# Setup phase reworked: first two edge gathers started during setup, weight staging moved into XS, loads divided over separate semaphores and DMA queues

A Trainium2 kernel in raw Bass, reviewed for correctness before it was run.

## The reference

~~~python
import numpy as np
import jax
import jax.numpy as jnp
def _softmax(x, axis=-1):
    return jax.nn.softmax(x, axis=axis)
def _gelu(x):
    return jax.nn.gelu(x, approximate=True)
def _silu(x):
    return jax.nn.silu(x)
def _sigmoid(x):
    return jax.nn.sigmoid(x)
def _layernorm(x, axis=-1, eps=1e-05):
    m = jnp.mean(x, axis=axis, keepdims=True)
    v = jnp.var(x, axis=axis, keepdims=True)
    return (x - m) / jnp.sqrt(v + eps)
def _scatter_add(tgt, idx, src, axis=0):
    return tgt.at[idx].add(src)
def _segment_sum(src, seg, n):
    return jax.ops.segment_sum(src, seg, n)
kernel_name = 'mk_gnn_resnorm_d4_gnn_r64_c579d6'
def setup_inputs(seed: int=0):
    np.random.seed(seed)
    _w = jnp.asarray
    def _rec_inputs():
        import jax
        import jax.numpy as jnp
        _gk = jax.random.key(seed)
        x = -0.000202 + 1 * jax.random.normal(jax.random.fold_in(_gk, 1), (100000, 64), jnp.float32)
        src = jax.random.randint(jax.random.fold_in(_gk, 2), (25000,), 0, 100000, jnp.int32)
        dst = jnp.minimum((100000 * jax.random.uniform(jax.random.fold_in(_gk, 3), (25000,)) ** 2.0).astype(jnp.int32), 99999)
        _o = jnp.argsort(dst, stable=True)
        src = src[_o]
        dst = dst[_o]
        edge_attr_2 = -0.000414295 + 0.999828 * jax.random.normal(jax.random.fold_in(_gk, 12), (25000, 2), jnp.float32)
        return (x, src, dst, edge_attr_2)
    x, src, dst, edge_attr_2 = _rec_inputs()
    def _L0_gnn_setup():
        import jax, jax.numpy as jnp
        import numpy as np
        N_NODES = 100000
        N_EDGES = 15625
        DIM = 64
        key = jax.random.key(seed)
        k1, k2, k3, k4, k5, k6 = jax.random.split(key, 6)
        h = jax.random.normal(k1, (N_NODES, DIM), dtype=jnp.float32)
        proj_cosim = jax.random.normal(k2, (DIM, DIM), dtype=jnp.float32) * np.sqrt(2.0 / DIM)
        W_ffn = jax.random.normal(k3, (DIM, DIM), dtype=jnp.float32) * np.sqrt(1.0 / DIM)
        b_ffn = jax.random.normal(k4, (DIM,), dtype=jnp.float32) * 0.01
        src = jax.random.randint(k5, (N_EDGES,), 0, N_NODES, dtype=jnp.int32)
        dst = jax.random.randint(k6, (N_EDGES,), 0, N_NODES, dtype=jnp.int32)
        return {'h': h, 'proj_cosim': proj_cosim, 'W_ffn': W_ffn, 'b_ffn': b_ffn, 'src': src, 'dst': dst}
    _L0_gnn_all = _L0_gnn_setup()
    _L0_gnn_in = {k: v for k, v in _L0_gnn_all.items() if k in ('proj_cosim', 'W_ffn', 'b_ffn')}
    del _L0_gnn_all
    def _L1_gnn_setup():
        import jax, jax.numpy as jnp
        import numpy as np
        K = 3
        SLOPE = 0.01
        N_NODES = 50000
        N_EDGES = 12500
        D_IN = 64
        D_OUT = 64
        E_DIM = 2
        def _moments(z_e, Wm_list):
            moms = [z_e]
            mu = z_e.mean(axis=0, keepdims=True)
            for k in range(2, K + 1):
                mk = jnp.mean((z_e - mu) ** k, axis=0)
                mk = jnp.sign(mk) * jnp.abs(mk) ** (1.0 / k)
                moms.append(mk @ Wm_list[k - 2].T)
            return moms
        key = jax.random.key(seed)
        ks = jax.random.split(key, 10)
        s = 0.1
        return {'h': jax.random.normal(ks[0], (N_NODES, D_IN), dtype=jnp.float32), 'e': jax.random.normal(ks[1], (N_EDGES, E_DIM), dtype=jnp.float32), 'src': jax.random.randint(ks[2], (N_EDGES,), 0, N_NODES), 'dst': jax.random.randint(ks[3], (N_EDGES,), 0, N_NODES), 'W_fc': jax.random.normal(ks[4], (D_OUT, D_IN), dtype=jnp.float32) * s, 'W_attn': jax.random.normal(ks[5], (1, 2 * D_OUT * K + E_DIM), dtype=jnp.float32) * s, 'W_edge': jax.random.normal(ks[6], (E_DIM, E_DIM), dtype=jnp.float32) * s, 'W_e2n': jax.random.normal(ks[7], (D_OUT, E_DIM), dtype=jnp.float32) * s, 'W_m1': jax.random.normal(ks[8], (D_OUT, D_OUT), dtype=jnp.float32) * s, 'W_m2': jax.random.normal(ks[9], (D_OUT, D_OUT), dtype=jnp.float32) * s}
    _L1_gnn_all = _L1_gnn_setup()
    _L1_gnn_in = {k: v for k, v in _L1_gnn_all.items() if k in ('W_fc', 'W_attn', 'W_edge', 'W_e2n', 'W_m1', 'W_m2')}
    del _L1_gnn_all
    def _L2_gnn_setup():
        import jax, jax.numpy as jnp
        import numpy as np
        DIM = 64
        HEADS = 4
        N_NODES = 50000
        N_EDGES = 12500
        NEG_SLOPE = 0.2
        key = jax.random.key(seed)
        k1, k2, k3, k4, k5 = jax.random.split(key, 5)
        meta_x = jax.random.normal(k1, (N_NODES, DIM), dtype=jnp.float32)
        meta_edge_index = jax.random.randint(k2, (2, N_EDGES), 0, N_NODES, dtype=jnp.int64)
        glorot = float(np.sqrt(2.0 / (DIM + HEADS * DIM)))
        W = jax.random.normal(k3, (DIM, HEADS * DIM), dtype=jnp.float32) * glorot
        att_src = jax.random.normal(k4, (1, HEADS, DIM), dtype=jnp.float32) * glorot
        att_dst = jax.random.normal(k5, (1, HEADS, DIM), dtype=jnp.float32) * glorot
        bias = jnp.zeros((DIM,), dtype=jnp.float32)
        return {'meta_x': meta_x, 'meta_edge_index': meta_edge_index, 'W': W, 'att_src': att_src, 'att_dst': att_dst, 'bias': bias}
    _L2_gnn_all = _L2_gnn_setup()
    _L2_gnn_in = {k: v for k, v in _L2_gnn_all.items() if k in ('W', 'att_src', 'att_dst', 'bias')}
    del _L2_gnn_all
    def _L3_gnn_setup():
        import jax, jax.numpy as jnp
        import numpy as np
        N_NODES = 100000
        N_EDGES = 25000
        IN_CH = 64
        OUT_CH = 64
        key = jax.random.key(seed)
        ks = jax.random.split(key, 6)
        x = jax.random.normal(ks[0], (N_NODES, IN_CH), dtype=jnp.float32)
        edge_index = jax.random.randint(ks[1], (2, N_EDGES), 0, N_NODES, dtype=jnp.int64)
        W1 = jax.random.normal(ks[2], (2 * IN_CH, OUT_CH), dtype=jnp.float32) * (1.0 / np.sqrt(2 * IN_CH))
        b1 = jnp.zeros((OUT_CH,), dtype=jnp.float32)
        W2 = jax.random.normal(ks[3], (OUT_CH, OUT_CH), dtype=jnp.float32) * (1.0 / np.sqrt(OUT_CH))
        b2 = jnp.zeros((OUT_CH,), dtype=jnp.float32)
        return {'x': x, 'edge_index': edge_index, 'W1': W1, 'b1': b1, 'W2': W2, 'b2': b2}
    _L3_gnn_all = _L3_gnn_setup()
    _L3_gnn_in = {k: v for k, v in _L3_gnn_all.items() if k in ('W1', 'b1', 'W2', 'b2')}
    del _L3_gnn_all
    return {'x': x, 'src': src, 'dst': dst, 'edge_attr_2': edge_attr_2, 'L0_gnn_proj_cosim': _L0_gnn_in['proj_cosim'], 'L0_gnn_W_ffn': _L0_gnn_in['W_ffn'], 'L0_gnn_b_ffn': _L0_gnn_in['b_ffn'], 'L1_gnn_W_fc': _L1_gnn_in['W_fc'], 'L1_gnn_W_attn': _L1_gnn_in['W_attn'], 'L1_gnn_W_edge': _L1_gnn_in['W_edge'], 'L1_gnn_W_e2n': _L1_gnn_in['W_e2n'], 'L1_gnn_W_m1': _L1_gnn_in['W_m1'], 'L1_gnn_W_m2': _L1_gnn_in['W_m2'], 'L2_gnn_W': _L2_gnn_in['W'], 'L2_gnn_att_src': _L2_gnn_in['att_src'], 'L2_gnn_att_dst': _L2_gnn_in['att_dst'], 'L2_gnn_bias': _L2_gnn_in['bias'], 'L3_gnn_W1': _L3_gnn_in['W1'], 'L3_gnn_b1': _L3_gnn_in['b1'], 'L3_gnn_W2': _L3_gnn_in['W2'], 'L3_gnn_b2': _L3_gnn_in['b2']}
def reference(x, src, dst, edge_attr_2, L0_gnn_proj_cosim, L0_gnn_W_ffn, L0_gnn_b_ffn, L1_gnn_W_fc, L1_gnn_W_attn, L1_gnn_W_edge, L1_gnn_W_e2n, L1_gnn_W_m1, L1_gnn_W_m2, L2_gnn_W, L2_gnn_att_src, L2_gnn_att_dst, L2_gnn_bias, L3_gnn_W1, L3_gnn_b1, L3_gnn_W2, L3_gnn_b2):
    import jax
    import jax.numpy as jnp
    def _L0_gnn_ref(h, proj_cosim, W_ffn, b_ffn, src, dst):
        import jax, jax.numpy as jnp
        import numpy as np
        N_NODES = 100000
        N_EDGES = 15625
        DIM = 64
        n_nodes = h.shape[0]
        h_src = h[src]
        h_dst = h[dst]
        scale = jnp.linalg.norm(h_src) * jnp.linalg.norm(h_dst) + 1e-06
        cosim = h_src * h_dst / scale
        cosim = jax.nn.relu(cosim @ proj_cosim)
        gate = jnp.exp(jnp.clip(cosim.sum(-1, keepdims=True), -5.0, 5.0))
        src_diff = jax.ops.segment_sum(h_src - h_dst, dst, num_segments=n_nodes)
        h_diff = jax.ops.segment_sum(src_diff[src] * gate, dst, num_segments=n_nodes)
        out = jax.nn.relu(h_diff @ W_ffn.T + b_ffn)
        return out
    def _L1_gnn_ref(h, e, src, dst, W_fc, W_attn, W_edge, W_e2n, W_m1, W_m2):
        import jax, jax.numpy as jnp
        import numpy as np
        K = 3
        SLOPE = 0.01
        N_NODES = 50000
        N_EDGES = 12500
        D_IN = 64
        D_OUT = 64
        E_DIM = 2
        def _moments(z_e, Wm_list):
            moms = [z_e]
            mu = z_e.mean(axis=0, keepdims=True)
            for k in range(2, K + 1):
                mk = jnp.mean((z_e - mu) ** k, axis=0)
                mk = jnp.sign(mk) * jnp.abs(mk) ** (1.0 / k)
                moms.append(mk @ Wm_list[k - 2].T)
            return moms
        N = h.shape[0]
        D = W_fc.shape[0]
        z = h @ W_fc.T
        z_src = z[src]
        z_dst = z[dst]
        ex = e @ W_edge.T
        wm = [W_m1, W_m2]
        src_m = _moments(z_src, wm)
        dst_m = _moments(z_dst, wm)
        wa = W_attn[0]
        blk = [wa[i * D:(i + 1) * D] for i in range(2 * K)]
        w_e = wa[2 * K * D:]
        a = z_src @ blk[0] + z_dst @ blk[K] + ex @ w_e
        for k in range(1, K):
            a = a + src_m[k] @ blk[k] + dst_m[k] @ blk[K + k]
        att = jnp.where(a > 0, a, SLOPE * a)
        m = jax.ops.segment_max(att, dst, num_segments=N)
        expv = jnp.exp(att - m[dst])
        denom = jax.ops.segment_sum(expv, dst, num_segments=N)
        w = expv / denom[dst]
        ez = ex @ W_e2n.T
        msg = w[:, None] * (z_src + ez)
        return jax.ops.segment_sum(msg, dst, num_segments=N)
    def _L2_gnn_ref(meta_x, meta_edge_index, W, att_src, att_dst, bias):
        import jax, jax.numpy as jnp
        import numpy as np
        DIM = 64
        HEADS = 4
        N_NODES = 50000
        N_EDGES = 12500
        NEG_SLOPE = 0.2
        N = meta_x.shape[0]
        loops = jnp.arange(N, dtype=meta_edge_index.dtype)
        edge = jnp.concatenate([meta_edge_index, jnp.stack([loops, loops])], axis=1)
        src, dst = (edge[0], edge[1])
        x = (meta_x @ W).reshape(N, HEADS, DIM)
        a_src = jnp.sum(x * att_src, axis=-1)
        a_dst = jnp.sum(x * att_dst, axis=-1)
        logits = a_src[src] + a_dst[dst]
        logits = jax.nn.leaky_relu(logits, NEG_SLOPE)
        seg_max = jax.ops.segment_max(logits, dst, num_segments=N)
        ex = jnp.exp(logits - seg_max[dst])
        seg_sum = jax.ops.segment_sum(ex, dst, num_segments=N)
        alpha = ex / (seg_sum[dst] + 1e-16)
        msg = x[src] * alpha[:, :, None]
        out = jax.ops.segment_sum(msg, dst, num_segments=N)
        return out.mean(axis=1) + bias
    def _L3_gnn_ref(x, edge_index, W1, b1, W2, b2):
        import jax, jax.numpy as jnp
        import numpy as np
        N_NODES = 100000
        N_EDGES = 25000
        IN_CH = 64
        OUT_CH = 64
        src = edge_index[0]
        dst = edge_index[1]
        x_i = x[dst]
        x_j = x[src]
        edge_features = jnp.concatenate([x_i, x_j - x_i], axis=-1)
        h = jax.nn.relu(edge_features @ W1 + b1)
        edge_messages = h @ W2 + b2
        out = jax.ops.segment_max(edge_messages, dst, num_segments=x.shape[0])
        return jnp.where(jnp.isfinite(out), out, jnp.zeros_like(out))
    edge_index = jnp.stack([src, dst])
    x = _layernorm(x + _L0_gnn_ref(x, L0_gnn_proj_cosim, L0_gnn_W_ffn, L0_gnn_b_ffn, src, dst), axis=-1)
    x = _layernorm(x + _L1_gnn_ref(x, edge_attr_2, src, dst, L1_gnn_W_fc, L1_gnn_W_attn, L1_gnn_W_edge, L1_gnn_W_e2n, L1_gnn_W_m1, L1_gnn_W_m2), axis=-1)
    x = _layernorm(x + _L2_gnn_ref(x, edge_index, L2_gnn_W, L2_gnn_att_src, L2_gnn_att_dst, L2_gnn_bias), axis=-1)
    x = _layernorm(x + _L3_gnn_ref(x, edge_index, L3_gnn_W1, L3_gnn_b1, L3_gnn_W2, L3_gnn_b2), axis=-1)
    return x
_drawn_inputs = setup_inputs
def setup_inputs(seed=0):
    import zlib
    import numpy as np
    out = dict(_drawn_inputs(seed))
    spreads = {'L2_gnn_bias': (0.0, 0.1), 'L3_gnn_b1': (0.0, 0.31), 'L3_gnn_b2': (0.0, 0.1)}
    factors = {'edge_attr_2': 8.0,
     'L0_gnn_proj_cosim': 64.0,
     'L0_gnn_b_ffn': 8.0,
     'L1_gnn_W_attn': 3.453,
     'L1_gnn_W_edge': 8.0,
     'L1_gnn_W_e2n': 8.0,
     'L1_gnn_W_m1': 51.824,
     'L1_gnn_W_m2': 64.0,
     'L2_gnn_att_src': 3.618,
     'L2_gnn_att_dst': 21.873}
    for name, (base, spread) in spreads.items():
        noise = np.random.default_rng([zlib.crc32(name.encode()), seed]).standard_normal(out[name].shape)
        drawn = base * np.exp(spread * noise) if base else spread * noise
        out[name] = jnp.asarray(drawn.astype(out[name].dtype))
    for name, factor in factors.items():
        out[name] = (out[name] * factor).astype(out[name].dtype)
    return out
~~~

## The kernel before

This version passed the check below.

Parts that the change does not touch are left out, as marked.

~~~python
import numpy as np
from contextlib import ExitStack
from functools import partial
import concourse.bass as bass
from concourse import mybir
N, D, E = 100000, 64, 25000
SE = 1024
NS = (E + SE - 1) // SE
EP = NS * SE
LASTC = E - (NS - 1) * SE
HW = 512
NG = N // SE
RC = EP // 128
HEADS = 4
EPS = 1e-5
BIG = 3e38
FMAX = 3.4028234663852886e38
PARTS = 3
FAR = 1 << 20
F32, I32, U8, BF16 = mybir.dt.float32, mybir.dt.int32, mybir.dt.uint8, mybir.dt.bfloat16
A = mybir.AluOpType
ACT = mybir.ActivationFunctionType
AX = mybir.AxisListType.X
# ... lines 24 to 97 left out
def build(nc, a, out):
    ctx = ExitStack()
    with ctx:
        def sb(name, shape, dt=F32):
            return ctx.enter_context(nc.sbuf_tensor(name, shape, dt))
        def dram(name, shape, dt=F32):
            return nc.dram_tensor(name, shape, dt, kind="Internal").ap()
        class Sems:
            def __init__(self, prefix):
                self.prefix, self.made = prefix, {}
            def __call__(self, name):
                if name not in self.made:
                    self.made[name] = nc.alloc_semaphore(name=self.prefix + name)
# ... lines 111 to 119 left out
        XD = sb("XD", [128, NS * HW])
        XS = sb("XS", [128, NS * HW])
        SAME = sb("SAME", [128, NS * HW], U8)
        MORE = sb("MORE", [128, NS * HW], U8)
# ... lines 124 to 129 left out
        GA = sb("GA", [128, 2, HW])
        GB = sb("GB", [128, 2, HW])
# ... lines 132 to 138 left out
        NW = 9
        work = sb("work", [128, 2 * NW * HW])
        W = [[work[:, (par * NW + i) * HW:(par * NW + i + 1) * HW] for i in range(NW)] for par in range(2)]
        wk = W[0]
        XN = sb("XN", [128, 2, HW])
# ... lines 144 to 165 left out
        XNS = [XN[:, par, :] for par in range(2)]
        SMALL = [small[:, par, :] for par in range(2)]
        P = [ctx.enter_context(nc.psum_tensor(f"P{i}", [128, HW], F32)) for i in range(8)]
        BN = [[P[4 * par][:, :], P[4 * par + 2][:, :], P[4 * par + 3][:, :]] for par in range(2)]
        bff, relub, bias2, b1, b2, eps_t, eps_2 = (vec[:, i:i + 1] for i in (0, 1, 2, 4, 5, 6, 7))
        SRC = [XN[:, :, :].rearrange("p a c -> p (a c)").bitcast(I32), src_wide[:, :]]
        spread = sb("spread", [PARTS * 2 * HEADS, (HEADS + 1) * 128], BF16)
        spread_g = lambda g: spread[:, g * 128:(g + 1) * 128]
        spread_all = spread[0:2 * PARTS, HEADS * 128:(HEADS + 1) * 128]
        weight_rows = [GA[0:PARTS * 2 * HEADS, par, 0:HW // 2].bitcast(BF16) for par in range(2)]
        bias_row = sb("bias_row", [128, D])
        inv_scale, mu_s, mu_d, shift = (vec[:, i:i + 1] for i in range(8, 12))
        grad = sb("grad", [128, 4])
        row_same = sb("row_same", [128, RC])
        row_more = sb("row_more", [128, RC])
        row_neg = sb("row_neg", [128, RC])
        row_last = sb("row_last", [128, RC])
        ends = sb("ends", [128, 2 * HEADS])
        carry = cols[0:HEADS, 0, 0:512].bitcast(F32)
        carry_in = sb("carry_in", [128, HEADS])
        S = Sems("su_")
        wl = GA[:, :, :].rearrange("p a c -> p (a c)")
        wl2 = GB[:, :, :].rearrange("p a c -> p (a c)")
        Wsb, Att, Wfc_n, Blk, Wed, We2, Wm, Asum = (wl[:, 0:256], wl[:, 256:768], wl[0:64, 768:896], wl[0:64, 900:906],
                                                    wl[0:2, 908:910], wl2[0:2, 0:64], wl2[:, 64:192], wl2[:, 192:320])
        Wmn = work[0:64, 2048:2304].rearrange("p (k c) -> p k c", k=2)
        W1a, IW, CW, we_t, Pr = wl2[:, 320:448], wl2[:, 448:576], wl2[:, 576:704], wl[0:2, 912:913], wl2[:, 704:960]
        sml = small[:, 0, :]
        before, grow, rest = XS[:, 0:RC].bitcast(I32), XS[:, 256:256 + RC], XS[:, 512:512 + RC]
        with nc.Block() as block:
            blocks = [(proj, "proj"), (wffn, "wffnT"), (wfc, "wfcT"), (w1s, "w1b"), (w2, "w2"), (W1a, "w1a")]
            loads = [0]
            @block.sync
            def _(sp):
                def ld(dst, src):
                    sp.dma_start(dst, src).then_inc(S("load"), 16)
                    loads[0] += 16
                sp.wait_ge(S("zero"), 1)
                for h in range(2):
                    lo, hi = h * 64, h * 64 + 64
                    for t, name in blocks:
                        ld(t[lo:hi, lo:hi], a[name])
                    for k in range(HEADS):
                        ld(wh[k][lo:hi, lo:hi], a["w2l"][:, k * D:(k + 1) * D])
                    ld(Wsb[lo:hi, :], a["w2l"])
                    for i, name in enumerate(["b_ffn", "bias2", "b1", "b2"]):
                        ld(vec[lo:hi, (0, 2, 4, 5)[i]:(0, 2, 4, 5)[i] + 1], a[name].rearrange("(p o) -> p o", o=1))
                    ld(Wfc_n[:, h * 64:h * 64 + 64], a["wfc"])
                ld(Att, a["att"].rearrange("(o c) -> o c", o=1).to_broadcast([128, 512]))
                ld(bias_row[:, :], a["bias2"].rearrange("(o c) -> o c", o=1).to_broadcast([128, D]))
                ld(Blk, a["blkT"])
                ld(Wed, a["wedge"])
                ld(We2, a["we2nT"])
                ld(we_t, a["we"])
                for k in range(2):
                    for h in range(2):
                        ld(Wmn[:, k, h * 64:h * 64 + 64], a[f"wm{k + 1}"])
                for k, (t, off) in enumerate([(row_same, 0), (row_neg, 1), (row_more, 2)]):
                    ld(t[:, :].bitcast(I32), a["dst_pad"][off:off + EP].rearrange("(p c) -> p c", p=128))
                ld(before[1:128, :], a["dst_pad"][1:1 + 127 * RC].rearrange("(p c) -> p c", c=RC))
                for i, t in enumerate([ident, center, total, fold, ones]):
                    ld(t[:, :], a["const"][:, i * 128:(i + 1) * 128])
                ld(work[0:PARTS * 2 * HEADS, 2560:2560 + (HEADS + 1) * 128], a["spread"])
                ld(src_i[:, :], a["src_l"])
                ld(dst_i[:, :], a["dst_l"])
                ld(seg_i[:, :], a["next_l"])
                sp.wait_ge(S("load"), loads[0])
                sp.sem_inc(S("loaded"), 1)
                sp.wait_ge(S("fill"), 1)
                sp.dma_start(table[0][EP:2 * EP, :].rearrange("(p c) f -> p (c f)", p=128), XD[:, :]).then_inc(S("init"), 16)
                sp.wait_ge(S("init"), 16)
            @block.gpsimd
            def _(pool):
                pool.iota(row_i[:, :].rearrange("p (s j) -> p s j", j=8), [[SE, NS], [1, 8]], base=0,
                          channel_multiplier=8).then_inc(S("iota"), 1)
                pool.memset(XD[:, :], 0.0).then_inc(S("fill"), 1)
            @block.vector
            def _(dve):
                step = [0]
                def link(ins):
                    step[0] += 1
                    ins.then_inc(S("dve"), 1)
                    dve.wait_ge(S("dve"), step[0])
                for t in [proj, wffn, wfc, w1s, w2, eprj, *wh]:
                    dve.memset(t[:, :], 0.0)
                for t in [one_l, two_l, car]:
                    dve.memset(t[:, :], 0.0)
                dve.memset(stat[:, :, :], 0.0)
                dve.memset(W1a, 0.0)
                dve.memset(before, 0)
                dve.memset(eps_2, EPS * EPS)
                dve.memset(unit_row[:, :], 1.0)
                dve.memset(step_up[:, 0, RC:RC + 1], 1.0)
                dve.memset(step_up[:, 1, RC:RC + 1], 0.0)
                link(dve.memset(eps_t, EPS))
                dve.nop().then_inc(S("zero"), 1)
                dve.wait_ge(S("loaded"), 1)
                dve.wait_ge(S("iota"), 1)
                dve.tensor_copy(spread[:, :], work[0:PARTS * 2 * HEADS, 2560:2560 + (HEADS + 1) * 128])
                link(dve.tensor_tensor(t_i[:, :], dst_i[:, :], seg_i[:, :], A.is_equal))
                link(dve.scalar_tensor_tensor(seg_i[:, :], t_i[:, :], float(FAR), dst_i[:, :], A.mult, A.add))
                link(dve.tensor_scalar(dst_i[:, :], dst_i[:, :], float(N - 1), None, A.min))
                link(dve.tensor_copy(src_f[:, :].rearrange("p (s h q) -> p s h q", h=2, q=4),
                                     src_i[:, :].rearrange("p (s q h) -> p s h q", h=2, q=4)))
                link(dve.tensor_tensor(grow, row_neg[:, :].bitcast(I32), before, A.subtract))
                link(dve.tensor_copy(step_up[:, 0, 0:RC], grow))
                link(dve.tensor_tensor(rest, grow, step_up[:, 0, 0:RC], A.subtract))
                link(dve.tensor_copy(step_up[:, 1, 0:RC], rest))
                link(dve.tensor_copy(first_dst[:, :], row_neg[:, 0:1].bitcast(I32)))
                link(dve.memset(first_dst[0:1, :], -1.0))
                for t in (row_same, row_more):
                    link(dve.tensor_tensor(t[:, :], t[:, :].bitcast(I32), row_neg[:, :].bitcast(I32), A.is_equal))
                link(dve.tensor_scalar(row_neg[:, :], row_same[:, :], -1.0, BIG, A.add, A.mult))
                link(dve.tensor_scalar(row_last[:, :], row_more[:, :], 0.0, None, A.is_equal))
                link(dve.tensor_scalar(relub, bff, 0.0, None, A.max))
                link(dve.tensor_tensor(Asum[:, 0:64], Wsb[:, 0:64], Wsb[:, 64:128], A.add))
                link(dve.tensor_tensor(Asum[:, 64:128], Wsb[:, 128:192], Wsb[:, 192:256], A.add))
                link(dve.memset(Wm, 0.0))
                link(dve.tensor_tensor(Wm[0:64, 0:64], Asum[0:64, 0:64], Asum[0:64, 64:128], A.add))
                link(dve.tensor_tensor(Wm[64:128, 64:128], Asum[64:128, 0:64], Asum[64:128, 64:128], A.add))
                link(dve.scalar_tensor_tensor(IW, Wm, 1.0 / HEADS, ident[:, :], A.mult, A.add))
# ... lines 287 to 297 left out
                link(dve.tensor_tensor(w1d[:, :], W1a, w1s[:, :], A.subtract))
                dve.nop().then_inc(S("folded"), 1)
                dve.wait_ge(S("pe"), 1)
                link(dve.tensor_copy(CW, P[0][:, 0:128]))
# ... lines 302 to 307 left out
                for k in range(2):
                    link(dve.tensor_copy(grad[:, k:k + 3:2], P[3][:, 4 + 2 * k:6 + 2 * k]))
                dve.nop().then_inc(S("cw"), 1)
                dve.wait_ge(S("pe"), 2)
                link(dve.tensor_copy(chain[:, :], P[4][:, 0:128]))
                link(dve.tensor_reduce(red[:, 0:1], bias_row[:, :], AX, A.add))
                link(dve.tensor_scalar(red[:, 1:2], red[:, 0:1], 1.0 / D, None, A.mult))
                link(dve.tensor_scalar(bias_row[:, :], bias_row[:, :], red[:, 1:2], None, A.subtract))
            @block.tensor
            def _(pe):
                pe.wait_ge(S("folded"), 1)
                pe.matmul(P[0][:, 0:128], center[:, :], IW, start=True, stop=True)
                pe.matmul(P[1][:, 0:6], Wfc_n, Blk, start=True, stop=True)
                for h in range(2):
                    pe.matmul(P[2][64 * h:64 * h + 2, 0:64], Wed, We2, start=True, stop=True)
                    pe.matmul(P[2][64 * h:64 * h + 2, 64:65], Wed, we_t, start=True, stop=True)
                for k in range(2):
                    last = pe.matmul(P[3][:, 4 + 2 * k:6 + 2 * k], Wmn[:, k, :], Blk[:, 1 + k:5 + k:3], start=True, stop=True)
                last.then_inc(S("pe"), 1)
                pe.wait_ge(S("cw"), 1)
                pe.transpose(P[5][:, 0:128], CW, ident[:, :]).then_inc(S("pet"), 1)
                pe.wait_ge(S("cwt"), 1)
                pe.matmul(P[4][:, 0:128], wk[0][:, 0:128], center[:, :], start=True, stop=True).then_inc(S("pe"), 1)
            @block.scalar
            def _(act):
                act.wait_ge(S("pet"), 1)
                act.activation(wk[0][:, 0:128], P[5][:, 0:128], ACT.Copy).then_inc(S("cwt"), 1)
        S.done()
        def at(t, s):
            return t[:, bass.ds(s * HW, HW)]
        def rows_of(t, first):
            return t[bass.ds(first, SE), :].rearrange("(p j) f -> p (j f)", p=128)
        def gather_rounds(pool, S, look, table_k):
            for s in range(NS):
                par = s % 2
                pool.wait_ge(S(f"slot_free{par}"), s // 2 + 1)
                for j in range(8):
                    pool.indirect_dma_start(GA[:, par, j * D:(j + 1) * D], None, table_k,
                                            bass.IndirectOffsetOnAxis(ap=look[:, s * 8 + j:s * 8 + j + 1], axis=0)
                                            ).then_inc(S(f"gathered{par}"), 16)
        def transpose4(pe, dst, src):
            for q in range(4):
                ins = pe.transpose(dst[:, q * 128:(q + 1) * 128], src[:, q * 128:(q + 1) * 128], ident[:, :])
            return ins
# ... lines 352 to 410 left out
        BACK = [W[0][5], W[1][5]]
        def pass_back(dve, S, run=None):
# ... lines 413 to 416 left out
            def body(s, par, k, n):
                dve.wait_ge(S(f"back_free{par}"), k)
                settle(dve, S("settled"))
                B = BACK[par]
                for h in (1, 0):
                    lo, hi = 64 * h, 64 * h + 64
                    other = slice(64 - lo, 128 - lo)
                    x, more = (at(t, (NS - 1) - s)[lo:hi, :] for t in (XD, MORE))
                    dve.tensor_tensor_scan(B[lo:hi, ::-1], more, x, car[lo:hi, :], A.mult, A.add).then_inc(S(f"back{h}"), 1)
                    dve.wait_ge(S(f"back{h}"), n)
                    dve.tensor_copy(car[other, :], B[lo:hi, 0:1]).then_inc(S(f"back_carry{h}"), 1)
                    dve.wait_ge(S(f"back_carry{h}"), n)
            if run is None:
# ... lines 430 to 449 left out
        def dense_pe(pe, T, par, k, b):
            VT = W[par][0]
# ... lines 452 to 467 left out
        def biased(dve, T, par, k):
            Y = W[par][2]
# ... lines 470 to 521 left out
        NODES = 2 * NS
# ... lines 523 to 554 left out
        def softmax_rows(block, S, logits, weights, K, slope, own):
            view = lambda i: work[:, i * 1024:i * 1024 + K * RC].rearrange("p (h c) -> p h c", h=K)
            L, T, R, X = (view(i) for i in range(4))
            LO, XO = (g[:, :, :].rearrange("p a c -> p (a c)")[:, 0:K * RC].rearrange("p (h c) -> p h c", h=K) for g in (GA, GB))
# ... lines 559 to 562 left out
            def _(sp):
# ... lines 564 to 568 left out
                for part in range(PARTS):
                    for h in range(K):
                        sp.dma_start(weights[part * K + h, :].rearrange("(p c) -> p c", p=128),
                                     half[part][:, h * RC:(h + 1) * RC]).then_inc(S("store"), 16)
                sp.wait_ge(S("store"), 16 * K * PARTS)
            rounds = [0]
            @block.vector
            def _(dve):
# ... lines 577 to 581 left out
                def scan(src, dst, mask, op0, op1, start, down=False):
# ... lines 583 to 590 left out
                    link(dve.tensor_copy(ends[:, HEADS:HEADS + K], red[:, 0:1].to_broadcast([128, K])))
                    dve.nop().then_inc(S("ends"), 1)
                    dve.wait_ge(S("ends_row"), r)
                    link(dve.tensor_copy(carry[0:K, 0:256], P[0][0:K, 0:256]))
                    link(dve.memset(carry[0:K, 256:385], start))
                    into = carry[0:K, 256:384] if down else carry[0:K, 257:385]
                    link(dve.tensor_tensor_scan(d(into), d(carry[0:K, 128:256]), d(carry[0:K, 0:128]), start, op0, op1))
                    dve.nop().then_inc(S("carry"), 1)
                    dve.wait_ge(S("carry_in"), r)
                    link(dve.tensor_copy(carry_in[:, 0:K], P[1][:, 0:K]))
                    for h in range(K):
                        link(dve.tensor_tensor_scan(d(dst[:, h, :]), d(mask[:, :]), d(src[:, h, :]), carry_in[:, h:h + 1], op0, op1))
                def spread(t, dst):
                    link(dve.tensor_tensor(t, t, all_(row_last), A.mult))
                    scan(t, dst, row_more, A.mult, A.add, 0.0, down=True)
# ... lines 606 to 617 left out
                link(dve.tensor_tensor(L, L, R, A.subtract))
                dve.nop().then_inc(S("shifted"), 1)
                dve.wait_ge(S("exp"), 1 + own)
                scan(X, T, row_same, A.mult, A.add, 0.0)
# ... lines 622 to 628 left out
                for part in range(PARTS):
                    link(dve.tensor_copy(half[part], flat if part == 0 else rest))
                    if part < PARTS - 1:
                        link(dve.tensor_tensor(rest, flat if part == 0 else rest, half[part], A.subtract))
                dve.nop().then_inc(S("weights"), 1)
            @block.scalar
            def _(act):
                act.wait_ge(S("shifted"), 1)
                act.activation(X, L, ACT.Exp).then_inc(S("exp"), 1)
                if own:
                    act.activation(XO, LO, ACT.Exp).then_inc(S("exp"), 1)
            @block.tensor
            def _(pe):
                for r, down in enumerate((False, True, False, True)):
                    pe.wait_ge(S("ends"), r + 1)
                    pe.transpose(P[0][0:K, 0:128], ends[:, 0:K], ident[:, :])
                    pe.transpose(P[0][0:K, 128:256], ends[:, HEADS:HEADS + K], ident[:, :]).then_inc(S("ends_row"), 1)
                    pe.wait_ge(S("carry"), r + 1)
                    src = carry[0:K, 257:385] if down else carry[0:K, 256:384]
                    pe.transpose(P[1][:, 0:K], src, ident[0:K, 0:K]).then_inc(S("carry_in"), 1)
        SA = Sems("a_")
        with nc.Block() as block:
            @block.gpsimd
            def _(pool):
                for s in range(NS):
                    par, k = s % 2, s // 2 + 1
                    pool.wait_ge(SA(f"slot_free{par}"), k)
                    for buf, look in ((GA, src_i), (GB, dst_i)):
                        for j in range(8):
                            pool.indirect_dma_start(buf[:, par, j * D:(j + 1) * D], None, a["x"],
                                                    bass.IndirectOffsetOnAxis(ap=look[:, s * 8 + j:s * 8 + j + 1], axis=0)
                                                    ).then_inc(SA(f"gathered{par}"), 16)
            ends_bank = lambda par, side: P[4 * par + side][:, :]
            block_of = lambda par, q: P[4 * par + q // 2][:, q % 2 * 256:q % 2 * 256 + RC + 1]
            steps = lambda par: W[par][8].bitcast(BF16)
            @block.tensor
            def _(pe):
                for par in range(2):
                    pe.sem_inc(SA(f"slot_free{par}"), 1)
                def edge(T, s, par, k):
                    first = isinstance(k, int) and k == 1
                    yield 0
                    pe.wait_ge(T("gathered"), k * 256)
                    if not first:
                        pe.wait_ge(T("ranked"), 2 * k - 2)
                    transpose4(pe, ends_bank(par, 0), GA[:, par, :])
                    transpose4(pe, ends_bank(par, 1), GB[:, par, :]).then_inc(T("ends_fm"), 1)
                    dense = dense_pe(pe, T, par, k, 2)
                    yield next(dense)
                    for _ in dense:
                        pass
                    pe.wait_ge(T("ends_fm"), k)
                    pe.sem_inc(T("slot_free"), 1)
                    yield 4
                    pe.wait_ge(T("scan1"), k)
                    pe.wait_ge(T("sum_d"), k)
                    transpose4(pe, ends_bank(par, 1), W[par][7]).then_inc(T("x_em"), 1)
                def lookup(T, s, par, k):
# ... lines 687 to 689 left out
                    for h in range(2):
# ... lines 691 to 693 left out
                        for q in range(4):
                            for part in range(2):
                                ins = pe.matmul(block_of(par, q), steps(par)[:, h * HW + q * 128:h * HW + (q + 1) * 128],
                                                step_up[:, part, 0:RC + 1], start=(part == 0), stop=(part == 1))
                        ins.then_inc(T("blocks"), 1)
                pipelined(pe, SA, None, edge, lookup)
            @block.scalar
            def _(act):
                def edge(T, s, par, k):
# ... lines 703 to 709 left out
                    act.activation(W[par][1][0:hi, 0:n_cols], bank[0][0:hi, 0:n_cols], ACT.Square,
                                   accum_out=stat[0:hi, 0, bass.ds(s, 1)]).then_inc(T("sum_s"), 1)
                    act.wait_ge(T("sum_s"), k)
                    act.activation(W[par][1][0:hi, 0:n_cols], bank[1][0:hi, 0:n_cols], ACT.Square,
                                   accum_out=stat[0:hi, 1, bass.ds(s, 1)]).then_inc(T("sum_d"), 1)
                    act.wait_ge(T("sum_d"), k)
                    yield from dense_square(act, T, par, k, 3)
# ... lines 717 to 733 left out
            def _(dve):
# ... lines 735 to 738 left out
                def edge(T, s, par, k):
                    V, F = W[par][8], W[par][7]
# ... lines 741 to 747 left out
                    dve.wait_ge(T("ends"), k)
                    dve.tensor_tensor(V, at(XS, s), at(XD, s), A.subtract).then_inc(T("v"), 1)
                    dve.wait_ge(T("v"), k)
                    seg_scan(dve, T, k, V, F, at(SAME, s), A.mult, A.add)
# ... lines 752 to 769 left out
                def lookup(T, s, par, k):
# ... lines 771 to 775 left out
                    for h in range(2):
                        yield (3, 5)[h]
                        dve.wait_ge(T("blocks"), 2 * k - 1 + h)
                        for pair in range(2):
                            dve.tensor_copy(chunk[:, bass.ds(s * 8 + (h * 4 + pair * 2), 2)], P[4 * par + pair][:, RC:RC + 257:256])
# ... lines 781 to 788 left out
            def _(sp):
# ... lines 790 to 813 left out
                all_stored(sp, SA)
                sp.wait_ge(SA("out_stored0"), 48 * (NS // 2 + 2))
                sp.wait_ge(SA("out_stored1"), 48 * (NS // 2 + 1))
        SA.done()
        SB = Sems("b_")
        with nc.Block() as block:
            @block.vector
            def _(dve):
# ... lines 822 to 826 left out
                link(dve.tensor_reduce(red[:, 0:2], stat[:, 0:2, :], AX, A.add))
                dve.nop().then_inc(SB("sums"), 1)
                place = wk[0][:, 0:RC]
                own_row = wk[0][:, RC:2 * RC]
# ... lines 831 to 864 left out
        with nc.Block() as block:
            @block.gpsimd
            def _(pool):
                gather_rounds(pool, S0, look_i, table[0])
            @block.vector
            def _(dve):
                def gate(T, s, par, k):
                    yield 0
                    dve.tensor_tensor(W[par][0], at(XS, s), at(XD, s), A.mult).then_inc(T("product"), 1)
                    yield 4
                    dve.wait_ge(T("logit"), k)
                    dve.tensor_scalar(W[par][2], P[4 * par + 1][:, :], -5.0, 5.0, A.max, A.min).then_inc(T("clipped"), 1)
                def sums(T, s, par, k):
                    V, F = W[par][8], W[par][7]
# ... lines 879 to 890 left out
            def _(pe):
# ... lines 892 to 901 left out
                def sums(T, s, par, k):
                    bank = P[4 * par][:, :]
                    yield 0
                    pe.wait_ge(T("gathered"), k * 128)
                    transpose4(pe, bank, GA[:, par, :]).then_inc(T("sums_fm"), 1)
                    pe.wait_ge(T("sums_fm"), k)
                    pe.sem_inc(T("slot_free"), 1)
# ... lines 909 to 933 left out
        with nc.Block() as block:
            @block.gpsimd
            def _(pool):
                gather_rounds(pool, S1, look_i, table[1])
            @block.vector
# ... lines 939 to 941 left out
            def _(pe):
# ... lines 943 to 945 left out
                def states(T, s, par, k):
                    yield 3
                    pe.wait_ge(S1(f"gathered{par}"), k * 128)
                    pe.wait_ge(S1(f"fm_kept{par}"), k)
                    transpose4(pe, P[4 * par + 1], GA[:, par, :]).then_inc(S1(f"fm{par}"), 1)
                    pe.wait_ge(S1(f"fm{par}"), k)
                    pe.sem_inc(S1(f"slot_free{par}"), 1)
                nodes_tensor(pe, S1, 0, (2, states))
            @block.scalar
            def _(act):
                def states(T, s, par, k):
# ... lines 957 to 966 left out
                    act.activation(W[par][7][0:hi, 0:c], bank[0:hi, 0:c], ACT.Copy, accum_out=stat[0:hi, 2, bass.ds(s, 1)])
                    act.activation(at(XS, s), bank[:, :], ACT.Copy).then_inc(S1(f"fm_kept{par}"), 1)
                nodes_scalar(act, S1, 0, (2, states))
            @block.sync
# ... lines 971 to 973 left out
        def load_attributes(sp, T, s, par):
            for h in range(2):
                sp.dma_start(W[par][1][64 * h:64 * h + 2, :], a["attr"][:, bass.ds(s * SE + h * HW, HW)]).then_inc(T("eat"), 16)
        def load_weights(sp, T, w, par, s):
            for h in range(2):
                sp.dma_start(weight_rows[par][h:2 * w.shape[0]:2, :], w[:, bass.ds(s * SE + h * HW, HW)]).then_inc(T("weights"), 16)
        S2 = Sems("e_")
        with nc.Block() as block:
            @block.vector
            def _(dve):
# ... lines 984 to 991 left out
                link(dve.tensor_reduce(red[:, 0:2], stat[:, 2:4, :], AX, A.add))
                dve.nop().then_inc(S2("sums"), 1)
                dve.wait_ge(S2("folded"), 1)
                link(dve.tensor_copy(red[:, 2:4], P[0][:, 0:2]))
                dve.nop().then_inc(S2("means"), 1)
                dve.wait_ge(S2("mu"), 1)
                link(dve.tensor_scalar(vec[:, 9:11], P[1][:, 0:2], -1.0 / E, None, A.mult))
                dve.nop().then_inc(S2("mu_ready"), 1)
                def stream(s, par, k):
                    T = of(S2, par)
                    hi, c = (64, LASTC) if isinstance(s, int) else (128, HW)
                    yield 2
                    for side, mu in enumerate((mu_s, mu_d)):
                        dve.wait_ge(T(f"square{side}"), k)
                        dve.scalar_tensor_tensor(W[par][5 + side][0:hi, 0:c], P[4 * par + side][0:hi, 0:c], mu[0:hi, :],
                                                 W[par][3 + side][0:hi, 0:c], A.add, A.mult,
                                                 accum_out=stat[0:hi, 5 + 2 * side, bass.ds(s, 1)]).then_inc(T(f"cube{side}"), 1)
                pairs(dve, stream)
                for par in range(2):
                    dve.wait_ge(S2(f"cube1{par}"), NS // 2 + 1 - par)
                    dve.wait_ge(S2(f"square1{par}"), NS // 2 + 1 - par)
                link(dve.tensor_reduce(red[:, 4:8], stat[:, 4:8, :], AX, A.add))
                dve.nop().then_inc(S2("moment_sums"), 1)
                dve.wait_ge(S2("moments"), 1)
                m = red[:, 8:12]
                link(dve.tensor_scalar(m, P[0][:, 4:8], 1.0 / E, None, A.mult))
                link(dve.scalar_tensor_tensor(red[:, 12:16], m, -1.0, m, A.mult, A.max))
                dve.nop().then_inc(S2("abs"), 1)
                link(dve.tensor_scalar(red[:, 16:20], m, 0.0, None, A.is_gt))
                link(dve.tensor_scalar(red[:, 20:24], m, 0.0, None, A.is_lt))
# ... lines 1022 to 1025 left out
                link(dve.tensor_reduce(red[:, 28:29], red[:, 16:20], AX, A.add))
                dve.nop().then_inc(S2("weighted"), 1)
                dve.wait_ge(S2("shifted"), 1)
                link(dve.tensor_copy(shift, P[0][:, 8:9]))
            @block.gpsimd
            def _(pool):
                pool.memset(small[:, 0, 0:4:2], 0.5).then_inc(S2("exponents"), 1)
                pool.memset(small[:, 0, 1:4:2], 1.0 / 3.0).then_inc(S2("exponents"), 1)
                pool.wait_ge(S2("exponents"), 2)
                pool.wait_ge(S2("abs"), 1)
                pool.tensor_tensor(red[:, 24:28], red[:, 12:16], small[:, 0, 0:4], A.pow).then_inc(S2("root"), 1)
            @block.tensor
            def _(pe):
# ... lines 1039 to 1043 left out
                def stream(s, par, k):
                    T = of(S2, par)
                    bank = [P[4 * par + i] for i in range(3)]
                    yield 0
                    pe.matmul(bank[0][:, :], wfc[:, :], at(XS, s), start=True, stop=True).then_inc(T("z"), 1)
                    pe.matmul(bank[1][:, :], wfc[:, :], at(XD, s), start=True, stop=True).then_inc(T("z"), 1)
                    pe.matmul(bank[2][0:2, :], one_l[:, 0:2], at(XS, s), start=True, stop=False)
# ... lines 1051 to 1064 left out
            def _(act):
                def stream(s, par, k):
                    T = of(S2, par)
# ... lines 1068 to 1070 left out
                    for side, mu in enumerate((mu_s, mu_d)):
                        act.activation(W[par][3 + side][0:hi, 0:c], P[4 * par + side][0:hi, 0:c], ACT.Square, bias=mu[0:hi, :],
                                       accum_out=stat[0:hi, 4 + 2 * side, bass.ds(s, 1)]).then_inc(T(f"square{side}"), 1)
                    yield 2
                    act.wait_ge(T("logit"), k)
# ... lines 1076 to 1079 left out
            def _(sp):
                for par in range(2):
                    sp.sem_inc(S2(f"row_free{par}"), 1)
                def stream(s, par, k):
                    T = of(S2, par)
# ... lines 1085 to 1088 left out
                    sp.wait_ge(T("row"), k)
                    sp.dma_start(logit1_d[bass.ds(s * SE, SE)].rearrange("(a c) -> a c", a=2), W[par][2][0:2, :]).then_inc(T("stored"), 16)
                    yield 5
                    sp.wait_ge(T("stored"), k * 16)
# ... lines 1093 to 1095 left out
        SF = Sems("f_")
# ... lines 1097 to 1100 left out
        with nc.Block() as block:
# ... lines 1102 to 1112 left out
            def _(pe):
                pe.wait_ge(S3("start"), 1)
                def message(T, s, par, k):
# ... lines 1116 to 1118 left out
                    pe.wait_ge(T("weights"), k * 32)
                    pe.matmul(P[4 * par + 1][:, :], spread_all, weight_rows[par][0:2 * PARTS, :], start=True, stop=True).then_inc(T("weights_fm"), 1)
                    pe.matmul(P[4 * par][:, :], eprj[:, :], W[par][1], start=False, stop=True).then_inc(T("message"), 1)
                pipelined(pe, S3, None, message, None, partial(norm_pe, pe), partial(back_pe, pe))
            @block.vector
            def _(dve):
# ... lines 1125 to 1138 left out
                def summed(T, s, par, k):
                    V, F = W[par][8], W[par][7]
# ... lines 1141 to 1154 left out
        with nc.Block() as block:
            @block.gpsimd
            def _(pool):
                gather_rounds(pool, S4, look_i, table[2])
            @block.vector
# ... lines 1160 to 1162 left out
            def _(pe):
# ... lines 1164 to 1166 left out
                def states(T, s, par, k):
                    yield 3
                    pe.wait_ge(S4(f"gathered{par}"), k * 128)
                    pe.wait_ge(S4(f"read{par}"), k)
                    transpose4(pe, P[4 * par + 1], GA[:, par, :]).then_inc(S4(f"fm{par}"), 1)
                    pe.wait_ge(S4(f"fm{par}"), k)
                    pe.sem_inc(S4(f"slot_free{par}"), 1)
# ... lines 1174 to 1181 left out
            def _(act):
                def states(T, s, par, k):
# ... lines 1184 to 1186 left out
                    act.wait_ge(S4(f"fm{par}"), k)
                    act.activation(at(XS, s), P[4 * par + 1][:, :], ACT.Copy).then_inc(S4(f"fm_kept{par}"), 1)
                def logits(T, s, par, k):
                    yield 3
# ... lines 1191 to 1195 left out
            def _(sp):
                for par in range(2):
                    sp.sem_inc(S4(f"row_free{par}"), 1)
                def logits(T, s, par, k):
                    yield 5
                    sp.wait_ge(S4(f"read{par}"), k + 1)
                    for h in range(2):
                        sp.dma_start(logit2_d[0:HEADS, bass.ds(s * SE + h * HW, HW)], W[par][7][h:8:2, :]).then_inc(S4(f"rows_stored{par}"), 16)
                        sp.dma_start(logit2_d[HEADS:3 * HEADS, bass.ds(((NS - 1) - s) * SE + h * HW, HW)], W[par][7][8 + h:24:2, :]).then_inc(S4(f"rows_stored{par}"), 16)
                def rows_free(T, s, par, k):
                    yield 0
# ... lines 1207 to 1210 left out
        SI = Sems("i_")
# ... lines 1212 to 1215 left out
        WB = lambda par, g: P[4 * par + (3, 2, 3, 2)[g]][:, :]
        KEPT = lambda par, g: (XN, GB)[g % 2][:, par, :]
        with nc.Block() as block:
# ... lines 1219 to 1228 left out
            def _(dve):
                zero_carry(dve, S5)
                def message(T, s, par, k):
                    DIFF = W[par][8]
                    yield 0
                    dve.tensor_tensor(DIFF, at(XS, s), at(XD, s), A.subtract).then_inc(T("diff"), 1)
                    dve.wait_ge(T("diff"), k)
                    for g in range(HEADS):
# ... lines 1237 to 1239 left out
                def summed(T, s, par, k):
                    F = W[par][7]
# ... lines 1242 to 1299 left out
        with nc.Block() as block:
            @block.gpsimd
            def _(pool):
                def gather(s):
                    par = s % 2
                    pool.wait_ge(S6(f"slot_free{par}"), s // 2 + 1)
                    for j in range(8):
                        pool.indirect_dma_start(GA[:, par, j * D:(j + 1) * D], None, table[3],
                                                bass.IndirectOffsetOnAxis(ap=look_i[:, s * 8 + j:s * 8 + j + 1], axis=0)
                                                ).then_inc(S6(f"gathered{par}"), 16)
                def scatter(s):
                    par = s % 2
# ... lines 1312 to 1383 left out
def kernel(**inputs):
# ... lines 1385 to 1415 left out
    for name, v in arrays.items():
        v = np.ascontiguousarray(v)
        given[f"in_{name}"] = v
        aps[name] = nc.dram_tensor(f"in_{name}", v.shape, mybir.dt.from_np(v.dtype), kind="ExternalInput").ap()
    out = nc.dram_tensor("out_x", [N, D], F32, kind="ExternalOutput").ap()
# ... lines 1421 to 1423 left out
~~~

## The change

The change overlaps the first two rounds of endpoint gathers with the setup phase, so phase A finds GA and GB already filled. The staged weights leave GA and GB for a part of XS that setup does not use. The index arrays are loaded first under their own semaphore, so the gathers need not wait for the weights. The twenty block-diagonal weight loads go to the Activation queue as soon as their targets are zeroed, which shortens the SP queue's list.

~~~diff
--- before.py
+++ after.py
@@ -182,11 +182,17 @@
         row_last = sb("row_last", [128, RC])
         ends = sb("ends", [128, 2 * HEADS])
         carry = cols[0:HEADS, 0, 0:512].bitcast(F32)
         carry_in = sb("carry_in", [128, HEADS])
-        S = Sems("su_")
-        wl = GA[:, :, :].rearrange("p a c -> p (a c)")
-        wl2 = GB[:, :, :].rearrange("p a c -> p (a c)")
+        def gather_ends(pool, s):
+            for buf, look in ((GA, src_i), (GB, dst_i)):
+                for j in range(8):
+                    pool.indirect_dma_start(buf[:, s % 2, j * D:(j + 1) * D], None, a["x"],
+                                            bass.IndirectOffsetOnAxis(ap=look[:, s * 8 + j:s * 8 + j + 1], axis=0)
+                                            ).then_inc(SA(f"gathered{s % 2}"), 16)
+        S, SA = Sems("su_"), Sems("a_")
+        wl = XS[:, 1024:2048]
+        wl2 = XS[:, 2048:3072]
         Wsb, Att, Wfc_n, Blk, Wed, We2, Wm, Asum = (wl[:, 0:256], wl[:, 256:768], wl[0:64, 768:896], wl[0:64, 900:906],
                                                     wl[0:2, 908:910], wl2[0:2, 0:64], wl2[:, 64:192], wl2[:, 192:320])
         Wmn = work[0:64, 2048:2304].rearrange("p (k c) -> p k c", k=2)
         W1a, IW, CW, we_t, Pr = wl2[:, 320:448], wl2[:, 448:576], wl2[:, 576:704], wl[0:2, 912:913], wl2[:, 704:960]
@@ -199,15 +205,13 @@
             def _(sp):
                 def ld(dst, src):
                     sp.dma_start(dst, src).then_inc(S("load"), 16)
                     loads[0] += 16
+                for t, name in ((src_i, "src_l"), (dst_i, "dst_l"), (seg_i, "next_l")):
+                    sp.dma_start(t[:, :], a[name]).then_inc(S("index"), 16)
                 sp.wait_ge(S("zero"), 1)
                 for h in range(2):
                     lo, hi = h * 64, h * 64 + 64
-                    for t, name in blocks:
-                        ld(t[lo:hi, lo:hi], a[name])
-                    for k in range(HEADS):
-                        ld(wh[k][lo:hi, lo:hi], a["w2l"][:, k * D:(k + 1) * D])
                     ld(Wsb[lo:hi, :], a["w2l"])
                     for i, name in enumerate(["b_ffn", "bias2", "b1", "b2"]):
                         ld(vec[lo:hi, (0, 2, 4, 5)[i]:(0, 2, 4, 5)[i] + 1], a[name].rearrange("(p o) -> p o", o=1))
                     ld(Wfc_n[:, h * 64:h * 64 + 64], a["wfc"])
@@ -225,11 +229,8 @@
                 ld(before[1:128, :], a["dst_pad"][1:1 + 127 * RC].rearrange("(p c) -> p c", c=RC))
                 for i, t in enumerate([ident, center, total, fold, ones]):
                     ld(t[:, :], a["const"][:, i * 128:(i + 1) * 128])
                 ld(work[0:PARTS * 2 * HEADS, 2560:2560 + (HEADS + 1) * 128], a["spread"])
-                ld(src_i[:, :], a["src_l"])
-                ld(dst_i[:, :], a["dst_l"])
-                ld(seg_i[:, :], a["next_l"])
                 sp.wait_ge(S("load"), loads[0])
                 sp.sem_inc(S("loaded"), 1)
                 sp.wait_ge(S("fill"), 1)
                 sp.dma_start(table[0][EP:2 * EP, :].rearrange("(p c) f -> p (c f)", p=128), XD[:, :]).then_inc(S("init"), 16)
@@ -238,8 +239,11 @@
             def _(pool):
                 pool.iota(row_i[:, :].rearrange("p (s j) -> p s j", j=8), [[SE, NS], [1, 8]], base=0,
                           channel_multiplier=8).then_inc(S("iota"), 1)
                 pool.memset(XD[:, :], 0.0).then_inc(S("fill"), 1)
+                pool.wait_ge(S("index_ready"), 1)
+                for s in range(2):
+                    gather_ends(pool, s)
             @block.vector
             def _(dve):
                 step = [0]
                 def link(ins):
@@ -249,23 +253,27 @@
                 for t in [proj, wffn, wfc, w1s, w2, eprj, *wh]:
                     dve.memset(t[:, :], 0.0)
                 for t in [one_l, two_l, car]:
                     dve.memset(t[:, :], 0.0)
+                dve.memset(W1a, 0.0)
+                dve.nop().then_inc(S("blocks_zero"), 1)
                 dve.memset(stat[:, :, :], 0.0)
-                dve.memset(W1a, 0.0)
                 dve.memset(before, 0)
                 dve.memset(eps_2, EPS * EPS)
                 dve.memset(unit_row[:, :], 1.0)
                 dve.memset(step_up[:, 0, RC:RC + 1], 1.0)
                 dve.memset(step_up[:, 1, RC:RC + 1], 0.0)
                 link(dve.memset(eps_t, EPS))
                 dve.nop().then_inc(S("zero"), 1)
-                dve.wait_ge(S("loaded"), 1)
-                dve.wait_ge(S("iota"), 1)
-                dve.tensor_copy(spread[:, :], work[0:PARTS * 2 * HEADS, 2560:2560 + (HEADS + 1) * 128])
+                dve.wait_ge(S("index"), 48)
                 link(dve.tensor_tensor(t_i[:, :], dst_i[:, :], seg_i[:, :], A.is_equal))
                 link(dve.scalar_tensor_tensor(seg_i[:, :], t_i[:, :], float(FAR), dst_i[:, :], A.mult, A.add))
                 link(dve.tensor_scalar(dst_i[:, :], dst_i[:, :], float(N - 1), None, A.min))
+                dve.nop().then_inc(S("index_ready"), 1)
+                dve.wait_ge(S("loaded"), 1)
+                dve.wait_ge(S("block_load"), 16 * 20)
+                dve.wait_ge(S("iota"), 1)
+                dve.tensor_copy(spread[:, :], work[0:PARTS * 2 * HEADS, 2560:2560 + (HEADS + 1) * 128])
                 link(dve.tensor_copy(src_f[:, :].rearrange("p (s h q) -> p s h q", h=2, q=4),
                                      src_i[:, :].rearrange("p (s q h) -> p s h q", h=2, q=4)))
                 link(dve.tensor_tensor(grow, row_neg[:, :].bitcast(I32), before, A.subtract))
                 link(dve.tensor_copy(step_up[:, 0, 0:RC], grow))
@@ -329,8 +337,14 @@
                 pe.wait_ge(S("cwt"), 1)
                 pe.matmul(P[4][:, 0:128], wk[0][:, 0:128], center[:, :], start=True, stop=True).then_inc(S("pe"), 1)
             @block.scalar
             def _(act):
+                act.wait_ge(S("blocks_zero"), 1)
+                for lo in (0, 64):
+                    for t, name in blocks:
+                        act.dma_start(t[lo:lo + 64, lo:lo + 64], a[name]).then_inc(S("block_load"), 16)
+                    for k in range(HEADS):
+                        act.dma_start(wh[k][lo:lo + 64, lo:lo + 64], a["w2l"][:, k * D:(k + 1) * D]).then_inc(S("block_load"), 16)
                 act.wait_ge(S("pet"), 1)
                 act.activation(wk[0][:, 0:128], P[5][:, 0:128], ACT.Copy).then_inc(S("cwt"), 1)
         S.done()
         def at(t, s):
@@ -645,27 +659,19 @@
                     pe.transpose(P[0][0:K, 128:256], ends[:, HEADS:HEADS + K], ident[:, :]).then_inc(S("ends_row"), 1)
                     pe.wait_ge(S("carry"), r + 1)
                     src = carry[0:K, 257:385] if down else carry[0:K, 256:384]
                     pe.transpose(P[1][:, 0:K], src, ident[0:K, 0:K]).then_inc(S("carry_in"), 1)
-        SA = Sems("a_")
         with nc.Block() as block:
             @block.gpsimd
             def _(pool):
-                for s in range(NS):
-                    par, k = s % 2, s // 2 + 1
-                    pool.wait_ge(SA(f"slot_free{par}"), k)
-                    for buf, look in ((GA, src_i), (GB, dst_i)):
-                        for j in range(8):
-                            pool.indirect_dma_start(buf[:, par, j * D:(j + 1) * D], None, a["x"],
-                                                    bass.IndirectOffsetOnAxis(ap=look[:, s * 8 + j:s * 8 + j + 1], axis=0)
-                                                    ).then_inc(SA(f"gathered{par}"), 16)
+                for s in range(2, NS):
+                    pool.wait_ge(SA(f"slot_free{s % 2}"), s // 2)
+                    gather_ends(pool, s)
             ends_bank = lambda par, side: P[4 * par + side][:, :]
             block_of = lambda par, q: P[4 * par + q // 2][:, q % 2 * 256:q % 2 * 256 + RC + 1]
             steps = lambda par: W[par][8].bitcast(BF16)
             @block.tensor
             def _(pe):
-                for par in range(2):
-                    pe.sem_inc(SA(f"slot_free{par}"), 1)
                 def edge(T, s, par, k):
                     first = isinstance(k, int) and k == 1
                     yield 0
                     pe.wait_ge(T("gathered"), k * 256)
~~~

## The check

The check is the build for the chip, then a run in the instruction-level simulator with its race detector on. The run must end, and the outputs must be finite and agree with the reference within bounds. The ways it can end:

A. it passes
B. a data race: two accesses to the same memory (SBUF, PSUM or DRAM) that nothing orders, a PSUM bank conflict among them
C. a semaphore race: a wait that different increments can meet, or an increment or clear that is not ordered with a wait and can change what the wait sees
D. deadlock or hang: instructions wait on each other for ever, whether the build finds the cycle, the simulator stops, or the run times out
E. NaN or inf turns up in an output or on the way
F. wrong values: finite, but they differ from the reference by more than the check allows
G. a read of memory that was never written or still holds another tile's data, or an access out of bounds
H. the build refuses the kernel: no space, an operand or instruction that the hardware rules do not allow, or a check of the builder such as low-precision accumulation
I. the chip stops the program with an error

## The review, before the run

**Zero-fill against the Activation loads (least trusted).** DVE zeroes `proj, wffn, wfc, w1s, w2, eprj, *wh`, then `one_l, two_l, car`, then `W1a`. It then runs `dve.nop().then_inc(S("blocks_zero"), 1)`. ACT waits for that value and DMAs into the diagonal blocks of the same tiles, `W1a` included.

None of these memsets carries an increment, and there is no `link` before the nop. `link` puts the increment on the instruction itself and makes DVE wait for it. Every other visible `dve.nop().then_inc(...)` follows a `link`, among them `zero`, `index_ready`, `folded`, `cw`, `ends`, `carry`. PE behaves alike, with `pe.wait_ge(T("ends_fm"), k)` before `pe.sem_inc(T("slot_free"), 1)`.

The Trainium skill's PSUM page says a nop is a sequencer instruction. Its increment can fire once earlier work is dispatched, so it is not a completion signal.

The first linked instruction after these memsets is `link(dve.memset(eps_t, EPS))`. It feeds `zero`, which ACT never waits for. So `blocks_zero` can reach 1 while the memsets run. The DVE write of `W1a`, at least, and the ACT DMA write to `W1a[lo:lo + 64, lo:lo + 64]` then have no order.

Before the change the same loads sat behind `sp.wait_ge(S("zero"), 1)`, which follows the linked memset. By timing, the values would probably come out right, because `W1a` is sixth in ACT's list. An ordering checker should still object.

**Gathers in setup.** DVE waits `index` >= 48, which is 3 loads x 16. It rewrites `seg_i` and clamps `dst_i` with linked instructions, then raises `index_ready`. Pool waits for it before reading `src_i` and `dst_i`. This nop follows a link, so it is safe.

**gathered counts.** Each round issues 2 x 8 DMAs x 16 = 256 on `gathered{par}`. PE waits `k * 256`. Rounds 0 and 1 supply k = 1 for each parity. Safe.

**slot_free counts.** PE's starting increments are gone and Pool now waits `s // 2` from s = 2. Rounds 2 and 3 need 1, rounds 4 and 5 need 2, and round 24 needs 12. PE adds one per round after `ends_fm`, so each reuse waits for the previous reader. No deadlock.

**Staging in XS.** NS = 25, so XS has 12800 columns. `before`, `grow` and `rest` end at 712 because RC = 200. `wl` takes 1024:2048 and `wl2` takes 2048:3072. The sizes match the 1024 columns of GA and GB, and nothing overlaps. Phase A writes XS only after the block ends, as it formerly overwrote GA and GB.

**GA and GB in setup.** No visible setup access remains except the gathers, so the early writes collide with nothing shown.

**block_load.** Two halves x (6 blocks + 4 heads) = 20 DMAs, and DVE waits 16 x 20 = 320. PE uses these tiles only after `folded`, which lies behind that wait. Safe.

**Remaining loads.** `loads[0]` is counted while tracing, so fewer SP loads still match its wait. The spread copy stays behind `loaded`, and `iota` is still waited for.

**Semaphore lifetime.** `SA` now lives across `S.done()`, whose body is not shown. If it clears only the semaphores in `made`, `gathered` survives. Clearing a whole number range would lose counts and hang. A small doubt remains.

**Numerics, shapes, dtypes.** Views have the same shapes and dtypes, and the arithmetic is unchanged. `Wm` and `W1a` are zeroed before partial fills.

The index, gather and slot chains close. The zero-fill handoff to ACT has no completion edge.

Chances: A 0.26, B 0.63, C 0.02, D 0.04, E 0.01, F 0.01, G 0.02, H 0.01, I 0.00.

Forecast: B.

## The result

The version failed with a data race.

~~~text
RaceCondition: Single-core race (core 0)
WRITE(proj) without proper synchronization with prior op WRITE(proj) which is DVE instruction #1, but this WRITE is only synchronized with DVE instructions through #0. The current op is SDMA packets on HWDGE queue of Activation (qActDynamicHW) engines 0,1,2,3,4,5,6,7,8,9,10,11,12,13,14,15 (#0 on engine 0).
Prior Instruction I-196 : DVE Memset out=[dt.float32@proj_set:[[128, 128], [1, 128]]] mode=Const constant=0 
Current Instruction I-346 : ACT DMACopy wait:S[su_blocks_zero]>=1 out=[dt.float32@proj_set:[[128, 64], [1, 64]]] in=[dt.float32@in_proj_set:[[64, 64], [1, 64]]] queue=qActDynamicHW mode=Copy oob_is_err=True cce_op=AluOpType.bypass single_packet=False ant_dge_precooked=False  update:S[su_block_load]+=16
~~~

## The repair

A later version passed the same check. Against the failing version:

~~~diff
--- before.py
+++ after.py
@@ -248,19 +248,19 @@
                 step = [0]
                 def link(ins):
                     step[0] += 1
                     ins.then_inc(S("dve"), 1)
                     dve.wait_ge(S("dve"), step[0])
                 for t in [proj, wffn, wfc, w1s, w2, eprj, *wh]:
                     dve.memset(t[:, :], 0.0)
                 for t in [one_l, two_l, car]:
                     dve.memset(t[:, :], 0.0)
-                dve.memset(W1a, 0.0)
+                link(dve.memset(W1a, 0.0))
                 dve.nop().then_inc(S("blocks_zero"), 1)
                 dve.memset(stat[:, :, :], 0.0)
                 dve.memset(before, 0)
                 dve.memset(eps_2, EPS * EPS)
                 dve.memset(unit_row[:, :], 1.0)
                 dve.memset(step_up[:, 0, RC:RC + 1], 1.0)
                 dve.memset(step_up[:, 1, RC:RC + 1], 0.0)
                 link(dve.memset(eps_t, EPS))
                 dve.nop().then_inc(S("zero"), 1)
~~~

## Why

The fault is the new hand-off from DVE to the Activation queue:

`dve.memset(W1a, 0.0)`
`dve.nop().then_inc(S("blocks_zero"), 1)`

The memsets before this nop, from `proj` through `car` to `W1a`, carry no increment, and DVE waits for none of them. The nop is the only source of `blocks_zero`. The Trainium skill's PSUM page says that a nop's increment shows earlier work dispatched, not finished. So `blocks_zero` can reach 1 while the memsets are still writing.

Before these loads ACT waits only for that value. Its first DMA in the loop over `blocks` writes the block `t[lo:lo + 64, lo:lo + 64]` of `proj`. This is the printed pair:

- The prior instruction is the DVE Memset of `proj`, DVE instruction #1.
- The current instruction is the ACT DMACopy into `proj`, with `wait:S[su_blocks_zero]>=1`.

The message says the DMA is "only synchronized with DVE instructions through #0". The wait therefore brought no completion of #1. The report falls on `proj` because it is the first tile in ACT's list. The other tiles in that list, `W1a` and `wh` included, had no better ordering, since they hang on the same wait.

The version before had no such gap. Its block loads stood on SP behind `sp.wait_ge(S("zero"), 1)`. The nop that raises `zero` followed `link(dve.memset(eps_t, EPS))`, which made DVE wait for a memset issued after all the zero fills of the block tiles. The change moved the loads to an earlier signal and left that wait behind.

The repair changes one line: `link(dve.memset(W1a, 0.0))`. `link` puts an increment on the memset itself and makes DVE wait for it before it reaches the nop. `W1a` is the last memset ahead of the nop, and DVE's queue is in order, so its completion is taken to stand for the earlier ones too. The passing run shows that the checker accepts this one edge for the whole list, as it had accepted the one after `eps_t`.

This is a cure, not only silence. Given that order, the DMA can now start only after the zero fill has finished. The later `link` on `eps_t` still works, because `step` is counted while the code is traced and moves up by one.

Nothing else in the change needed repair to pass this check. The early gathers, the staging in `XS`, the separate `index` semaphore, the shifted `slot_free` counts and the `SA` object made before `S.done()` all stand unchanged in the version that passed. Moving the `W1a` memset ahead of `stat` is no cause either.

The run stopped at the first race, so it does not show what values the failing version would have given. It does not show which other tiles the checker would have named.

## On a chip

It could do harm: a memset landing after the DMA would put zeros over the loaded weights, and nothing in the kernel would report it. This rests on the Trainium skill's PSUM page, where a nop's increment can fire while earlier engine work is in flight. How often it would happen is not shown, and DMA latency may hide it most of the time.

## The review in hindsight

The review named the cause and chose the right letter. The deciding step was to ask what the increment on `blocks_zero` proves: "None of these memsets carries an increment, and there is no `link` before the nop." Comparing that nop with the visible ones that follow a `link`, and with the old wait on `zero`, turned an odd-looking line into a missing edge.

One point is looser than it needed to be. "The DVE write of `W1a`, at least" puts the weight on the last memset. With no completion edge from any of these memsets, the first DMA in ACT's list was already unordered, and the tool reported `proj`. The order of `blocks` and the single ACT wait show this without a run. The closed suspicions about gathers, counts and staging all held in the passing version.

## What to carry to other kernels

When a load moves to another queue or to an earlier signal, find the instruction whose completion that signal stands for. An increment on a nop by itself says nothing about engine work still in flight, so look for an increment on the producing instruction itself or on a later compute instruction of the same engine, or for a wait on such an increment or an explicit drain before the nop. Where one increment stands for several producers, check that they are on one engine that runs them in order, or that the signalling engine has waited for each of them first; DMAs need not complete in the order of issue. When a new signal is cut in ahead of an old one, check that the wait which gave the old one its meaning was copied as well.
